# A change to a kernel

A Trainium2 kernel in Tile for eight cores. Each change is traced through the code before it is run; then its result is given, and at the end why.

## The inputs

From the reference program:

~~~python
kernel_name = 'mk_xattn_seq_d2_seqx_r2_84c247'
~~~

The reference program's inputs, by name, type and shape, before any split over the cores:

~~~text
x: bfloat16 [8, 224, 512]
ctx_1024: bfloat16 [8, 750, 512]
L0_xattn_W_qkv: bfloat16 [1536, 512]
L0_xattn_b_qkv: bfloat16 [1536]
L0_xattn_W_o: bfloat16 [512, 512]
L0_xattn_b_o: bfloat16 [512]
L0_xattn_ln_gamma: bfloat16 [512]
L0_xattn_ln_beta: bfloat16 [512]
L1_xattn_Wq: bfloat16 [512, 512]
L1_xattn_bq: bfloat16 [512]
L1_xattn_Wk: bfloat16 [512, 512]
L1_xattn_bk: bfloat16 [512]
L1_xattn_Wv: bfloat16 [512, 512]
L1_xattn_bv: bfloat16 [512]
L1_xattn_Wo: bfloat16 [512, 512]
L1_xattn_bo: bfloat16 [512]
L1_xattn_gamma: bfloat16 [512]
L1_xattn_beta: bfloat16 [512]
~~~

## The kernel

This version passes the check below.

~~~python
import concourse.tile as tile
import concourse.bass as bass
from concourse import mybir
from concourse.masks import make_identity
def input_shard_spec():
    a = ("core_a", "core_b", "hbm")
    return {"x": (a, None, None), "ctx_1024": (a, None, None)}
KVN = [128, 128, 128, 128, 128, 110]
HALVES = [(0, 128), (128, 96)]
GROUPS = [(0, 1, 4, 5), (2, 3, 6, 7), (8, 9, 12, 13), (10, 11, 14, 15)]
SCALE = 1.0 / (32.0 ** 0.5)
def kernel(tc, ins, outs):
    nc = tc.nc
    bf = mybir.dt.bfloat16
    f32 = mybir.dt.float32
    AF = mybir.ActivationFunctionType
    ALU = mybir.AluOpType
    out = outs[0]
    import contextlib
    with contextlib.ExitStack() as es:
        sb = es.enter_context(tc.tile_pool(name="sbp", bufs=1))
        wk = es.enter_context(tc.tile_pool(name="wkp", bufs=2))
        ps_s = es.enter_context(tc.tile_pool(name="ps_s", bufs=2, space=bass.MemoryType.PSUM))
        ps_a = es.enter_context(tc.tile_pool(name="ps_a", bufs=1, space=bass.MemoryType.PSUM))
        ps_c = es.enter_context(tc.tile_pool(name="ps_c", bufs=1, space=bass.MemoryType.PSUM))
        ps_m = es.enter_context(tc.tile_pool(name="ps_m", bufs=2, space=bass.MemoryType.PSUM))
        ident = sb.tile([128, 128], bf, name="ident")
        make_identity(nc, ident[:])
        mhalf = sb.tile([128, 1], f32, name="mhalf")
        nc.gpsimd.memset(mhalf[:], -0.5)
        ctx_n = sb.tile([128, 6, 512], bf, name="ctx_n")
        x_n = sb.tile([128, 2, 512], bf, name="x_n")
        cx = ins["ctx_1024"]
        qkv = ins["L0_xattn_W_qkv"]
        c5 = cx[0, 0:640, :].rearrange("(k p) d -> p k d", p=128)
        wkn = sb.tile([128, 2, 512], bf, name="wkn")
        wqn = sb.tile([128, 2, 512], bf, name="wqn")
        wk_src = qkv[512:1024, :].rearrange("(t p) i -> p t i", p=128)
        wq_src = qkv[0:512, :].rearrange("(t p) i -> p t i", p=128)
        nc.sync.dma_start(out=wkn[:], in_=wk_src[:, 0:2, :])
        nc.sync.dma_start(out=ctx_n[:, 0:3, :], in_=c5[:, 0:3, :])
        nc.sync.dma_start(out=ctx_n[:, 3:5, :], in_=c5[:, 3:5, :])
        nc.sync.dma_start(out=ctx_n[:110, 5, :], in_=cx[0, 640:750, :])
        nc.sync.dma_start(out=wqn[:], in_=wq_src[:, 0:2, :])
        nc.sync.dma_start(out=x_n[:, 0, :], in_=ins["x"][0, 0:128, :])
        nc.sync.dma_start(out=x_n[:96, 1, :], in_=ins["x"][0, 128:224, :])
        biasA_n = sb.tile([12, 128], bf, name="biasA_n")
        biasB_n = sb.tile([16, 128], bf, name="biasB_n")
        def row(ap):
            return ap.rearrange("(t p) -> t p", p=128)
        nc.gpsimd.dma_start(out=biasA_n[:], in_=row(ins["L0_xattn_b_qkv"][:]))
        for i, nm in enumerate(["L1_xattn_bq", "L1_xattn_bk", "L0_xattn_ln_gamma", "L0_xattn_ln_beta"]):
            nc.gpsimd.dma_start(out=biasB_n[4 * i:4 * i + 4, :], in_=row(ins[nm][:]))
        BQ = [0, 12]
        BK = [4, 16]
        G0, B0 = 20, 24
        WT = {}
        def loadw(nm, ap):
            t = sb.tile([128, 4, 512], bf, name="wt_" + nm)
            nc.sync.dma_start_transpose(out=t[:], in_=ap)
            WT[nm] = t
        WT["k0"] = sb.tile([128, 4, 512], bf, name="wt_k0")
        WT["q0"] = sb.tile([128, 4, 512], bf, name="wt_q0")
        def bcast(nm, ap, eng=None):
            t = sb.tile([128, 512], bf, name=nm)
            (eng or nc.sync).dma_start(out=t[:], in_=ap.partition_broadcast(128))
            return t
        loadw("v0", qkv[1024:1536, :])
        bvb = [bcast("bvb0", ins["L0_xattn_b_qkv"][1024:1536])]
        nc.sync.dma_start_transpose(out=WT["k0"][:, :, 256:512], in_=qkv[768:1024, :])
        nc.sync.dma_start_transpose(out=WT["q0"][:, :, 256:512], in_=qkv[256:512, :])
        loadw("k1", ins["L1_xattn_Wk"][:, :])
        loadw("o0", ins["L0_xattn_W_o"][:, :])
        bob = [bcast("bob0", ins["L0_xattn_b_o"][:])]
        loadw("q1", ins["L1_xattn_Wq"][:, :])
        bvb.append(bcast("bvb1", ins["L1_xattn_bv"][:]))
        loadw("v1", ins["L1_xattn_Wv"][:, :])
        bob.append(bcast("bob1", ins["L1_xattn_bo"][:]))
        gb0 = bcast("gb0", ins["L0_xattn_ln_gamma"][:])
        bb0 = bcast("bb0", ins["L0_xattn_ln_beta"][:])
        loadw("o1", ins["L1_xattn_Wo"][:, :])
        gb1 = bcast("gb1", ins["L1_xattn_gamma"][:])
        bb1 = bcast("bb1", ins["L1_xattn_beta"][:])
        P = []
        for i in range(12):
            t = sb.tile([128, 2, 4, 128], bf, name=f"P{i}")
            P.append(t)
        pcount = [0]
        ctxT = sb.tile([128, 4, 768], bf, name="ctxT")
        xT = sb.tile([128, 4, 224], bf, name="xT")
        x1T = sb.tile([128, 4, 224], bf, name="x1T")
        biasT = sb.tile([128, 28], f32, name="biasT")
        KT = [sb.tile([128, 4, 768], bf, name=f"KT{l}") for l in range(2)]
        QT = [sb.tile([128, 4, 224], bf, name=f"QT{l}") for l in range(2)]
        V = [sb.tile([128, 6, 16, 33], bf, name=f"V{l}") for l in range(2)]
        for l in range(2):
            nc.gpsimd.memset(KT[l][:, :, 750:768], 0.0)
            nc.gpsimd.memset(V[l][:, :, :, 32:33], 1.0)
        def T(dst_ps, src, n):
            nc.tensor.transpose(dst_ps, src, ident[:n, :n])
        prot = [0]
        def pro_ps():
            order = [(ps_m, "m"), (ps_s, "s"), (ps_c, "c"), (ps_a, "av"), (ps_s, "s"), (ps_m, "m")]
            pool, tag = order[prot[0] % len(order)]
            prot[0] += 1
            return pool.tile([128, 4, 128], bf, name="ptr", tag=tag)
        def evac(dst, src, eng):
            if eng == 0:
                nc.vector.tensor_copy(dst, src)
            else:
                nc.scalar.copy(dst, src)
        def tr_ctx(k, eng):
            n = KVN[k]
            pt = pro_ps()
            for j in range(4):
                T(pt[:, j, :n], ctx_n[:n, k, j * 128:(j + 1) * 128], n)
            evac(ctxT[:, :, k * 128:k * 128 + n], pt[:, :, :n], eng)
        def tr_x(hf, eng):
            q0, qn = HALVES[hf]
            pt = pro_ps()
            for j in range(4):
                T(pt[:, j, :qn], x_n[:qn, hf, j * 128:(j + 1) * 128], qn)
            evac(xT[:, :, q0:q0 + qn], pt[:, :, :qn], eng)
        def tr_w(nm, src, t, eng):
            pt = pro_ps()
            for j in range(4):
                T(pt[:, j, :], src[:, t, j * 128:(j + 1) * 128], 128)
            evac(WT[nm][:, :, t * 128:(t + 1) * 128], pt[:], eng)
        def tr_bias(src, n, off):
            pt = ps_c.tile([128, 16], bf, name="ptb", tag="c")
            T(pt[:, :n], src[:, :], n)
            nc.vector.tensor_copy(biasT[:, off:off + n], pt[:, :n])
        def kproj(l, t, c):
            pk = ps_m.tile([128, 375], f32, name="pk", tag="m")
            for j in range(4):
                nc.tensor.matmul(pk[:], WT[f"k{l}"][:, j, t * 128:(t + 1) * 128],
                                 ctxT[:, j, c * 375:(c + 1) * 375], start=(j == 0), stop=(j == 3))
            nc.vector.tensor_scalar(KT[l][:, t, c * 375:(c + 1) * 375], pk[:],
                                    biasT[:, BK[l] + t:BK[l] + t + 1], None, op0=ALU.add)
        def vproj(l, k):
            n = KVN[k]
            pv = ps_m.tile([128, 16, 32], f32, name="pv", tag="m")
            for j in range(4):
                nc.tensor.matmul(pv[:n], ctxT[:, j, k * 128:k * 128 + n], WT[f"v{l}"][:, j, :],
                                 start=(j == 0), stop=(j == 3))
            nc.vector.tensor_tensor(V[l][:n, k, :, 0:32], pv[:n],
                                    bvb[l][:n].rearrange("p (h d) -> p h d", d=32), op=ALU.add)
        def qproj0(t):
            pq = ps_m.tile([128, 224], f32, name="pq", tag="m")
            for j in range(4):
                nc.tensor.matmul(pq[:], WT["q0"][:, j, t * 128:(t + 1) * 128], xT[:, j, :], start=(j == 0), stop=(j == 3))
            nc.vector.tensor_scalar(QT[0][:, t, :], pq[:], biasT[:, BQ[0] + t:BQ[0] + t + 1], None, op0=ALU.add)
        def qproj1(hf):
            q0, qn = HALVES[hf]
            pq = ps_c.tile([128, 4, 128], f32, name="pq1", tag="c")
            for t in range(4):
                for j in range(4):
                    nc.tensor.matmul(pq[:, t, :qn], WT["q1"][:, j, t * 128:(t + 1) * 128],
                                     x1T[:, j, q0:q0 + qn], start=(j == 0), stop=(j == 3))
            nc.vector.tensor_tensor(QT[1][:, :, q0:q0 + qn], pq[:, :, :qn],
                                    biasT[:, BQ[1]:BQ[1] + 4].unsqueeze(2).to_broadcast([128, 4, qn]), op=ALU.add)
        dens = sb.tile([128, 2, 2, 2, 8], f32, name="dens")
        res = {}
        pows = {}
        xr = {}
        ctxT_o = {(l, hf): sb.tile([128, 4, 128], bf, name=f"co{l}{hf}") for l in range(2) for hf in range(2)}
        def scores_unit(l, hf, gi, ui, loc):
            q0, qn = HALVES[hf]
            hs = GROUPS[gi]
            s = ps_s.tile([128, 2, 4, 128], f32, name="s", tag="s")
            p = P[pcount[0] % len(P)]
            pcount[0] += 1
            if ui < 2:
                seq = [(hs[2 * ui + b], k, b, k) for k in range(4) for b in range(2)]
            else:
                seq = [(hs[2 * r + b], 4 + i, b, 2 * r + i) for r in range(2) for i in range(2) for b in range(2)]
            for h, k, b, slot in seq:
                t, g = h // 4, h % 4
                nc.tensor.matmul(s[:, b, slot, :qn], KT[l][32 * g:32 * g + 32, t, k * 128:(k + 1) * 128],
                                 QT[l][32 * g:32 * g + 32, t, q0:q0 + qn], start=True, stop=True,
                                 tile_position=(32 * g, 0))
                loc[h, k] = (p, b, slot)
            nc.scalar.activation(p[:, :, :, :qn], s[:, :, :, :qn], AF.Exp, scale=SCALE)
        def av_group(l, hf, gi, loc, av):
            for h in GROUPS[gi]:
                for k in range(6):
                    p, b, slot = loc[h, k]
                    n = KVN[k]
                    nc.tensor.matmul(av[:, h % 8, :], p[:n, b, slot, :], V[l][:n, k, h, :], start=(k == 0), stop=(k == 5))
        def norm_part(l, hf, hb, av):
            q0, qn = HALVES[hf]
            d = dens[:qn, l, hf, hb, :]
            nc.vector.reciprocal(d, av[:qn, :, 32])
            cn = wk.tile([128, 8, 32], bf, name="cn", tag="cn")
            nc.vector.tensor_tensor(cn[:qn], av[:qn, :, 0:32], d.unsqueeze(2).to_broadcast([qn, 8, 32]), op=ALU.mult)
            pt = ps_c.tile([128, 2, 128], bf, name="ptc", tag="c")
            cf = cn[:].rearrange("p h d -> p (h d)")
            for j in range(2):
                T(pt[:, j, :qn], cf[:qn, j * 128:(j + 1) * 128], qn)
            nc.vector.tensor_copy(ctxT_o[l, hf][:, 2 * hb:2 * hb + 2, :qn], pt[:, :, :qn])
        def finish(l, hf):
            q0, qn = HALVES[hf]
            po = ps_c.tile([128, 512], f32, name="po", tag="c")
            for j in range(4):
                nc.tensor.matmul(po[:qn], ctxT_o[l, hf][:, j, :qn], WT[f"o{l}"][:, j, :], start=(j == 0), stop=(j == 3))
            y = wk.tile([128, 512], f32, name="y", tag="y")
            nc.vector.tensor_tensor(y[:qn], po[:qn], xr[l, hf][:qn], op=ALU.add)
            st = wk.tile([128, 6], f32, name="st", tag="st")
            nc.vector.bn_stats(st[:qn], y[:qn])
            mv = wk.tile([128, 2], f32, name="mv", tag="mv")
            nc.vector.bn_aggr(mv[:qn], st[:qn])
            ve = wk.tile([128, 1], f32, name="ve", tag="ve")
            nc.vector.tensor_scalar_add(ve[:qn], mv[:qn, 1:2], 1e-5)
            rs = wk.tile([128, 1], f32, name="rs", tag="rs")
            pows[l, hf] = nc.gpsimd.tensor_tensor(rs[:qn], ve[:qn], mhalf[:qn], op=ALU.pow)
            if l == 0:
                xh = wk.tile([128, 512], bf, name="xh", tag="xh")
                nc.vector.tensor_scalar(xh[:qn], y[:qn], mv[:qn, 0:1], rs[:qn], op0=ALU.subtract, op1=ALU.mult)
                pt = ps_c.tile([128, 4, 128], bf, name="ptx", tag="c")
                for j in range(4):
                    T(pt[:, j, :qn], xh[:qn, j * 128:(j + 1) * 128], qn)
                for j in range(4):
                    nc.vector.tensor_scalar(x1T[:, j, q0:q0 + qn], pt[:, j, :qn], biasT[:, G0 + j:G0 + j + 1],
                                            biasT[:, B0 + j:B0 + j + 1], op0=ALU.mult, op1=ALU.add)
                t = sb.tile([128, 512], f32, name=f"xr1_{hf}")
                nc.gpsimd.tensor_tensor(t[:qn], xh[:qn], gb0[:qn], op=ALU.mult)
                nc.gpsimd.tensor_tensor(t[:qn], t[:qn], bb0b[:qn], op=ALU.add)
                xr[1, hf] = t
            else:
                tt = wk.tile([128, 512], f32, name="tt", tag="tt")
                nc.vector.scalar_tensor_tensor(tt[:qn], y[:qn], mv[:qn, 0:1], gb1[:qn], op0=ALU.subtract, op1=ALU.mult)
                yo = sb.tile([128, 512], bf, name=f"yo{hf}")
                nc.vector.scalar_tensor_tensor(yo[:qn], tt[:qn], rs[:qn], bb1[:qn], op0=ALU.mult, op1=ALU.add)
                res[hf] = yo
        def attention(l, hf, fill):
            av = None
            pend = None
            def do_av(p):
                gi, loc = p
                nonlocal av
                if gi % 2 == 0:
                    av = ps_a.tile([128, 8, 33], f32, name="av", tag="av")
                av_group(l, hf, gi, loc, av)
                if gi % 2 == 1:
                    norm_part(l, hf, gi // 2, av)
            for gi in range(4):
                first = l == 0 and hf == 0 and gi == 0
                loc = g0loc if first else {}
                for ui in range(1 if first else 0, 3):
                    scores_unit(l, hf, gi, ui, loc)
                for f in fill.get(gi, []):
                    f()
                if pend is not None:
                    do_av(pend)
                pend = (gi, loc)
            for f in fill.get(4, []):
                f()
            do_av(pend)
        warm = sb.tile([128, 128], bf, name="warm")
        nc.vector.memset(warm[:], 0.5)
        wps = ps_a.tile([128, 128], f32, name="wps", tag="av")
        for _ in range(20):
            nc.tensor.matmul(wps[:], warm[:], warm[:], start=True, stop=True)
        tr_w("k0", wkn, 0, 0)
        tr_w("k0", wkn, 1, 1)
        for k in range(6):
            tr_ctx(k, k % 2)
        tr_bias(biasA_n, 12, 0)
        kproj(0, 0, 0)
        kproj(0, 0, 1)
        tr_w("q0", wqn, 0, 1)
        tr_x(0, 1)
        tr_x(1, 0)
        qproj0(0)
        g0loc = {}
        scores_unit(0, 0, 0, 0, g0loc)
        kproj(0, 1, 0)
        kproj(0, 1, 1)
        tr_w("q0", wqn, 1, 0)
        qproj0(1)
        for hf, (q0, qn) in enumerate(HALVES):
            t = sb.tile([128, 512], f32, name=f"xr0_{hf}")
            nc.gpsimd.tensor_tensor(t[:qn], x_n[:qn, hf, :], bob[0][:qn], op=ALU.add)
            xr[0, hf] = t
        bb0b = sb.tile([128, 512], f32, name="bb0b")
        nc.gpsimd.tensor_tensor(bb0b[:], bb0[:], bob[1][:], op=ALU.add)
        K = lambda l, t, c: (lambda: kproj(l, t, c))
        VV = lambda l, k: (lambda: vproj(l, k))
        attention(0, 0, {
            0: [lambda: tr_bias(biasB_n, 16, 12)] + [K(0, t, c) for t in (2, 3) for c in range(2)] + [lambda: qproj0(2), lambda: qproj0(3)],
            1: [VV(0, k) for k in range(6)],
        })
        attention(0, 1, {
            0: [lambda: finish(0, 0), K(1, 0, 0), K(1, 0, 1)],
            1: [K(1, 1, 0), K(1, 1, 1), lambda: qproj1(0)],
            2: [K(1, 2, 0), K(1, 2, 1)],
            3: [K(1, 3, 0), K(1, 3, 1)],
        })
        attention(1, 0, {
            0: [lambda: finish(0, 1), VV(1, 0), VV(1, 1), VV(1, 2)],
            1: [VV(1, 3), VV(1, 4), VV(1, 5)],
            2: [lambda: qproj1(1)],
        })
        attention(1, 1, {
            0: [lambda: finish(1, 0)],
        })
        finish(1, 1)
        evA = sb.tile([128, 8, 512], bf, name="evA")
        evB = sb.tile([128, 8, 512], bf, name="evB")
        for hf, ev in ((0, evA), (1, evB)):
            q0, qn = HALVES[hf]
            with tc.collective(replica_groups=[list(range(8))], shared_outs=[ev[:qn]], sems=1) as cc:
                (recv,) = cc.sems
                for sig in cc.barrier_signals:
                    tc.add_manual_dep(sig, pows[1, 0].ins.name, mybir.DependencyInfo(mybir.DependencyClass.NoSync, mybir.DependencyReason.DATA), reason="late")
                inc = cc.remote_dma_broadcast_einops(ev[:qn], res[hf][:qn], remote_sem=recv, repeat="R p f -> S p R f")
                cc.wait_inc(recv, inc, acquire=[ev[:qn]])
            nc.sync.dma_start(out=out[:, q0:q0 + qn, :].rearrange("b p f -> p b f"), in_=ev[:qn])
~~~

## The check

Each version is built for the chip and then run in the instruction-level simulator with its race detector on. The run must end, and the outputs must be finite and agree with the reference within bounds. A version can fail by a data race, a semaphore race, a deadlock, NaN or inf, wrong values, a read of memory that it has not written, or a refusal by the build. The simulator fills memory that was never written with NaN and refuses most reads of bytes that still belong to an earlier tile. Tile gives a tile its slot at its first write; tiles of one tag take their slots in the order in which the code first writes them, while other ready work may be reordered; a deadlock over slots is found when the kernel is built.

## Change 1, to the kernel above

~~~diff
--- before.py
+++ after.py
@@ -82,8 +82,10 @@
         gb1 = bcast("gb1", ins["L1_xattn_gamma"][:])
         bb1 = bcast("bb1", ins["L1_xattn_beta"][:])
         P = []
-        for i in range(12):
+        for i in range(16):
             t = sb.tile([128, 2, 4, 128], bf, name=f"P{i}")
+            if i >= 12:
+                nc.gpsimd.memset(t[:, :, :, 96:128], 0.0)
             P.append(t)
         pcount = [0]
         ctxT = sb.tile([128, 4, 768], bf, name="ctxT")
@@ -164,29 +166,39 @@
         pows = {}
         xr = {}
         ctxT_o = {(l, hf): sb.tile([128, 4, 128], bf, name=f"co{l}{hf}") for l in range(2) for hf in range(2)}
-        def scores_unit(l, hf, gi, ui, loc):
-            q0, qn = HALVES[hf]
-            hs = GROUPS[gi]
-            s = ps_s.tile([128, 2, 4, 128], f32, name="s", tag="s")
-            p = P[pcount[0] % len(P)]
-            pcount[0] += 1
-            if ui < 2:
-                seq = [(hs[2 * ui + b], k, b, k) for k in range(4) for b in range(2)]
+        def scores_step(l, hf, sg, kind):
+            q0, qn = HALVES[hf]
+            ss = [ps_s.tile([128, 2, 4, 128], f32, name=f"s{i}", tag="s") for i in range(2)]
+            pp = []
+            for i in range(2):
+                pp.append(P[pcount[0] % len(P)])
+                pcount[0] += 1
+            if kind < 2:
+                seq = [(2 * sg + kind, k, k) for k in range(4)]
             else:
-                seq = [(hs[2 * r + b], 4 + i, b, 2 * r + i) for r in range(2) for i in range(2) for b in range(2)]
-            for h, k, b, slot in seq:
-                t, g = h // 4, h % 4
-                nc.tensor.matmul(s[:, b, slot, :qn], KT[l][32 * g:32 * g + 32, t, k * 128:(k + 1) * 128],
-                                 QT[l][32 * g:32 * g + 32, t, q0:q0 + qn], start=True, stop=True,
-                                 tile_position=(32 * g, 0))
-                loc[h, k] = (p, b, slot)
-            nc.scalar.activation(p[:, :, :, :qn], s[:, :, :, :qn], AF.Exp, scale=SCALE)
-        def av_group(l, hf, gi, loc, av):
-            for h in GROUPS[gi]:
+                seq = [(2 * sg + r, 4 + i, 2 * r + i) for r in range(2) for i in range(2)]
+            for t, k, slot in seq:
+                for g in range(4):
+                    nc.tensor.matmul(ss[g // 2][:, g % 2, slot, :qn], KT[l][32 * g:32 * g + 32, t, k * 128:(k + 1) * 128],
+                                     QT[l][32 * g:32 * g + 32, t, q0:q0 + qn], start=True, stop=True,
+                                     tile_position=(32 * g, 0))
+                    loc[l, hf, 4 * t + g, k] = (pp[g // 2], g % 2, slot)
+            for i in range(2):
+                nc.scalar.activation(pp[i][:, :, :, :qn], ss[i][:, :, :, :qn], AF.Exp, scale=SCALE)
+        loc = {}
+        avt = {}
+        def av_tile(l, hf, t):
+            hb = t // 2
+            if t % 2 == 0:
+                avt[l, hf, hb] = ps_a.tile([128, 8, 33], f32, name="av", tag="av")
+            av = avt[l, hf, hb]
+            for h in range(4 * t, 4 * t + 4):
                 for k in range(6):
-                    p, b, slot = loc[h, k]
+                    p, b, slot = loc[l, hf, h, k]
                     n = KVN[k]
                     nc.tensor.matmul(av[:, h % 8, :], p[:n, b, slot, :], V[l][:n, k, h, :], start=(k == 0), stop=(k == 5))
+            if t % 2 == 1:
+                norm_part(l, hf, hb, av)
         def norm_part(l, hf, hb, av):
             q0, qn = HALVES[hf]
             d = dens[:qn, l, hf, hb, :]
@@ -232,30 +244,6 @@
                 yo = sb.tile([128, 512], bf, name=f"yo{hf}")
                 nc.vector.scalar_tensor_tensor(yo[:qn], tt[:qn], rs[:qn], bb1[:qn], op0=ALU.mult, op1=ALU.add)
                 res[hf] = yo
-        def attention(l, hf, fill):
-            av = None
-            pend = None
-            def do_av(p):
-                gi, loc = p
-                nonlocal av
-                if gi % 2 == 0:
-                    av = ps_a.tile([128, 8, 33], f32, name="av", tag="av")
-                av_group(l, hf, gi, loc, av)
-                if gi % 2 == 1:
-                    norm_part(l, hf, gi // 2, av)
-            for gi in range(4):
-                first = l == 0 and hf == 0 and gi == 0
-                loc = g0loc if first else {}
-                for ui in range(1 if first else 0, 3):
-                    scores_unit(l, hf, gi, ui, loc)
-                for f in fill.get(gi, []):
-                    f()
-                if pend is not None:
-                    do_av(pend)
-                pend = (gi, loc)
-            for f in fill.get(4, []):
-                f()
-            do_av(pend)
         warm = sb.tile([128, 128], bf, name="warm")
         nc.vector.memset(warm[:], 0.5)
         wps = ps_a.tile([128, 128], f32, name="wps", tag="av")
@@ -272,12 +260,6 @@
         tr_x(0, 1)
         tr_x(1, 0)
         qproj0(0)
-        g0loc = {}
-        scores_unit(0, 0, 0, 0, g0loc)
-        kproj(0, 1, 0)
-        kproj(0, 1, 1)
-        tr_w("q0", wqn, 1, 0)
-        qproj0(1)
         for hf, (q0, qn) in enumerate(HALVES):
             t = sb.tile([128, 512], f32, name=f"xr0_{hf}")
             nc.gpsimd.tensor_tensor(t[:qn], x_n[:qn, hf, :], bob[0][:qn], op=ALU.add)
@@ -286,24 +268,44 @@
         nc.gpsimd.tensor_tensor(bb0b[:], bb0[:], bob[1][:], op=ALU.add)
         K = lambda l, t, c: (lambda: kproj(l, t, c))
         VV = lambda l, k: (lambda: vproj(l, k))
-        attention(0, 0, {
-            0: [lambda: tr_bias(biasB_n, 16, 12)] + [K(0, t, c) for t in (2, 3) for c in range(2)] + [lambda: qproj0(2), lambda: qproj0(3)],
-            1: [VV(0, k) for k in range(6)],
-        })
-        attention(0, 1, {
-            0: [lambda: finish(0, 0), K(1, 0, 0), K(1, 0, 1)],
-            1: [K(1, 1, 0), K(1, 1, 1), lambda: qproj1(0)],
-            2: [K(1, 2, 0), K(1, 2, 1)],
-            3: [K(1, 3, 0), K(1, 3, 1)],
-        })
-        attention(1, 0, {
-            0: [lambda: finish(0, 1), VV(1, 0), VV(1, 1), VV(1, 2)],
-            1: [VV(1, 3), VV(1, 4), VV(1, 5)],
-            2: [lambda: qproj1(1)],
-        })
-        attention(1, 1, {
-            0: [lambda: finish(1, 0)],
-        })
+        QF = lambda t: (lambda: qproj0(t))
+        F = lambda l, hf: (lambda: finish(l, hf))
+        fill = {
+            0: [lambda: tr_w("q0", wqn, 1, 0), K(0, 1, 0), K(0, 1, 1), QF(1)],
+            1: [VV(0, 0), VV(0, 1), lambda: tr_bias(biasB_n, 16, 12)],
+            2: [K(0, 2, 0), K(0, 2, 1), QF(2)],
+            3: [K(0, 3, 0), K(0, 3, 1), QF(3)],
+            4: [VV(0, 2), VV(0, 3)],
+            5: [VV(0, 4), VV(0, 5)],
+            6: [K(1, 0, 0)],
+            7: [K(1, 0, 1)],
+            8: [F(0, 0), K(1, 1, 0)],
+            9: [K(1, 1, 1)],
+            10: [lambda: qproj1(0), K(1, 2, 0)],
+            11: [K(1, 2, 1)],
+            12: [K(1, 3, 0), K(1, 3, 1)],
+            13: [F(0, 1), VV(1, 0), VV(1, 1)],
+            14: [VV(1, 2), VV(1, 3)],
+            15: [VV(1, 4), VV(1, 5)],
+            16: [lambda: qproj1(1)],
+            20: [F(1, 0)],
+        }
+        steps = [(l, hf, sg, kind) for l in range(2) for hf in range(2) for sg in range(2) for kind in (0, 2, 1)]
+        pend = []
+        for i, (l, hf, sg, kind) in enumerate(steps):
+            scores_step(l, hf, sg, kind)
+            for f in fill.get(i, []):
+                f()
+            n = 0 if i < 5 or i == 14 else 2
+            for _ in range(n):
+                if pend:
+                    av_tile(*pend.pop(0))
+            if kind == 2:
+                pend.append((l, hf, 2 * sg))
+            elif kind == 1:
+                pend.append((l, hf, 2 * sg + 1))
+        while pend:
+            av_tile(*pend.pop(0))
         finish(1, 1)
         evA = sb.tile([128, 8, 512], bf, name="evA")
         evB = sb.tile([128, 8, 512], bf, name="evB")
~~~

### Trace

1. Hunks in order.
   - P: `range(12)` becomes `range(16)`, and P12 to P15 get a GpSimd memset of columns 96:128.
   - `scores_unit` becomes `scores_step`, with two tiles of tag "s" and two P tiles per step. `av_group` becomes `av_tile`, with tag "av" and dictionaries `loc` and `avt`.
   - `attention` is removed.
   - The early `scores_unit`, `kproj(0, 1, *)`, `tr_w("q0", wqn, 1, 0)` and `qproj0(1)` are removed.
   - The four attention calls become a loop over 24 steps with tables `fill` and `pend`.

2. Space. Each P tile is 2*4*128*2 = 2048 B per partition, so growth is 8 KiB. The main groups are WT 32768, P 32768, KT 12288, V 12672, evA and evB 16384, wk about 11.5 KB, broadcasts 8192, ctx_n and ctxT 12288. The whole comes to about 170 KB per partition, far below the roughly 208 KiB usable. In PSUM an "s" tile is 2*4*128*4 = 4096 B, two banks. Two buffers make 4 banks; "av" 1, "c" 1 and "m" 2 bring the total to 8, as before.

3. Do four row tiles now write one bank? The Trainium skill's PSUM page says that different row tiles may not access one bank at the same time. The write is `ss[g // 2][:, g % 2, slot, :qn]`, and `[:, b]` spans 4*128*4 = 2048 B, one bank. So g = 0, 1, 2, 3 go to s0 bank 0, s0 bank 1, s1 bank 0, s1 bank 1. Each row group has a bank to itself within a step. Between steps, the same slot is rewritten only after the Exp that read it, and that Exp followed all of its matmuls.

4. Is every part of s that Exp reads written? Kinds 0 and 1 give slots 0 to 3 from k = 0..3 for each g. Kind 2 gives `2 * r + i` = 0..3. Columns are `:qn` on both sides. All 128 partitions come from a 128-column KT block; block k=5 covers 640:768, where 750:768 holds the memset zeros. Covered.

5. P columns 96:128. `av_tile` loads `p[:n, b, slot, :]`, all 128 columns, while hf=1 writes only 96. Steps 0 to 5 (hf=0) use P0..P11, each fully written. Step 6 (hf=1) takes P12 and P13, step 7 P14 and P15; their upper columns come from `nc.gpsimd.memset(t[:, :, :, 96:128], 0.0)`. From step 8 P0 onward is reused with finite older columns. Step 14 has pcount 28, so P12, now written in full. Steps 18 to 23 (hf=1) use P4..P15, all written in full at some point or memset. No unwritten byte is read, and only rows `:qn` of av are used. The memset is SBUF on GpSimd, which is legal.

6. Are KT and QT ready for each step? Here code order matters, since Tile would see no dependency on a later writer.
   - Step 0: t=0; `kproj(0,0,0)`, `kproj(0,0,1)` and `qproj0(0)` precede it.
   - Step 1 (kind 2): t=0,1; fill 0 has `tr_w` for columns 128:256, then K(0,1,*) and QF(1).
   - Step 3: t=2; fill 2. Step 4: t=2,3; fill 3 has K(0,3,*) and QF(3).
   - Step 12: KT[1] t=0 from fills 6 and 7; QT[1] hf 0 from `qproj1(0)` in fill 10, whose x1T comes from F(0,0) in fill 8.
   - Step 13 needs K(1,1,*), fills 8 and 9. Step 15 needs K(1,2,*), fills 10 and 11. Step 16 needs K(1,3,*), fill 12.
   - Step 18: `qproj1(1)` is in fill 16, after F(0,1) in fill 13.
   biasT 12..27 comes in fill 1, before its first use in fill 6. All writers come first.

7. `pend` by hand. Step 1 appends (0,0,0), step 2 (0,0,1), step 4 (0,0,2); n=0 through step 4. Step 5 runs fill VV(0,4), VV(0,5), pops tiles 0 and 1, then appends tile 3. V[0] k=0..5 is complete by then (fills 1, 4, 5). Step 6 pops 2 and 3. Step 8 runs F(0,0): ctxT_o[0,0] got both halves at steps 5 and 6. Step 7 appends (0,1,0), popped at 8; (0,1,1) at 9, (0,1,2) at 11, (0,1,3) at 12; F(0,1) is at 13. Step 13 appends (1,0,0); step 14 has n=0; step 15 finishes V[1] through VV(1,5), then pops both. (1,0,2) is popped at 17 and (1,0,3) at 18; F(1,0) is at 20. At step 23 (1,1,2) is popped, and the final while loop pops (1,1,3) before `finish(1, 1)`.

8. Does P get overwritten before its AV? Reuse distance is 8 steps. P0, P1 (step 0) are read at step 5 and rewritten at step 8. P2, P3 (step 1, tiles 0 and 1) are read at 5, rewritten at 9. P8 to P11 (steps 4, 5) are read at 6, rewritten at 12, 13. P8 and P9 again (step 12) are read at 15, rewritten at 20. Reads always come first in code, so Tile orders the WAR.

9. Do heads and keys match? `loc[l, hf, 4 * t + g, k]` holds k=0..3 from kinds 0 or 1 with t = 2*sg+kind, and k=4,5 from kind 2 with r selecting t. `pp[g // 2], g % 2, slot` mirrors the s placement. `av[:, h % 8, :]` holds heads 8*hb to 8*hb+7, which is what `norm_part` writes to `2 * hb`. Each head's start/stop group runs its six k in succession, so a later `start` clearing the bank's bits finds earlier heads already complete.

10. Slots. Tag "av" has one buffer; a tile stays open from step 8 to 9, 11 to 12, 17 to 18 and so on. Does anything else first-write "av" meanwhile? The last `pro_ps` call is in fill 0: calls 0..10 precede, call 11 takes `order[5]`, tag "m". So nothing does. Tag "s": each step takes exactly two tiles, first writes at g=0 and g=2 in order; each frees after its own Exp, which needs only its own matmuls and P tiles whose readers come earlier. "c" and "m" users each end within their call. No cycle is left.

11. Collective end. `pows[1, 0]` is set by F(1,0) at step 20, before the signals' manual dependency names it, and `res[0]`, `res[1]` both exist. The o1 transpose feeds the matmuls behind that pow, and this order remains. Python names: `loc`, `avt` and `bb0b` are bound before the first call that needs them; no `GROUPS` or `g0loc` use remains.

12. No fault was found. The riskiest new access is the full-width read of P12..P15 in an hf=1 step, closed by the memset of 96:128. Next is four concurrent row tiles, closed by the one-bank-per-g index. The version is expected to pass.

Verdict before the run: it passes the check (chance of passing: 91 in 100).

### Result

The version passed the check.

## Why change 1 passed

A near version read memory that it had not written, or went out of bounds:

~~~text
concourse.bass_interp.WorkerFailure: Worker process crashed during simulation: 1 (exit code 1), 2 (exit code 1), 3 (exit code 1), 4 (exit code 1), 5 (exit code 1), 6 (exit code 1), 7 (exit code 1), 8 (exit code 1)
Worker 1 raised RuntimeError: Attempt to read data for sbuf tensor V1_198 (id: 55) accessed memory that's partially uninitialized
(The other workers' errors are in this exception's `raised`, and on stderr.)
~~~

From that version to this one:

~~~diff
--- before.py
+++ after.py
@@ -297,5 +297,5 @@
             for f in fill.get(i, []):
                 f()
-            n = 0 if i < 5 else (2 if len(pend) > 2 else 1)
+            n = 0 if i < 5 or i == 14 else 2
             for _ in range(n):
                 if pend:
~~~

The place that could most easily have broken is the softmax-times-V work for layer 1 at step 14. `av_tile` reads `V[l][:n, k, h, :]` for all six k, while V[1] is filled over three steps: `VV(1, 0), VV(1, 1)` in fill 13, `VV(1, 2), VV(1, 3)` in fill 14, `VV(1, 4), VV(1, 5)` in fill 15. Tile (1, 0, 0) enters `pend` at the end of step 13. `n = 0 if i < 5 or i == 14 else 2` keeps it there through step 14; step 15 runs its fills first, then pops (1, 0, 0) and (1, 0, 1).

The near version used `2 if len(pend) > 2 else 1`. Traced by hand, `pend` holds only (1, 0, 0) when step 14 pops, so n is 1 and the tile is emitted before k = 4 and 5 are written. Only the ones column 32 of those blocks holds data. That fits the message, "V1_198 ... partially uninitialized". The rule comes from the code and the message: a read emitted before its writer has no write to wait for. What those early reads would return on a chip is not run.

The trace in hindsight. The forecast was right. Step 7 decided it: it noted n=0 at step 14 and that step 15 finishes V[1] through `VV(1, 5)` and then pops both tiles. Step 12 named P12 to P15 as the riskiest access; the near failure lay in the V[1] order, which step 7 had closed without calling it fragile. The pass settles the memset columns, in the simulator, and the slot order, when the kernel is built; the row-tile banks rest on the code as step 3 counted them, since nothing printed says that the check tests for two row tiles in one bank, and the space total in step 2 stayed approximate.

To carry over. When a change replaces fixed calls by a step table and a queue, list for each popped item every block it reads and confirm that all writers are emitted in the same or an earlier step ahead of the pop, especially where one buffer is filled over several steps.
